# A change to a kernel

A Trainium2 kernel in raw Bass. Each change is traced through the code before it is run; then its result is given, and at the end why.

## The inputs

From the reference program:

~~~python
kernel_name = 'mk_flamingo_gated_d1_seqx_r8_75d11d'
~~~

The reference program's inputs, by name, type and shape:

~~~text
x: float32 [4, 512, 128]
ctx_1024: float32 [4, 77, 128]
mask_BxS2_bk0: bool [4, 77]
g_xattn: float32 [1]
g_ffn: float32 [1]
L0_xattn_W_Q: float32 [128, 128]
L0_xattn_b_Q: float32 [128]
L0_xattn_W_K: float32 [128, 128]
L0_xattn_b_K: float32 [128]
L0_xattn_W_V: float32 [128, 128]
L0_xattn_b_V: float32 [128]
L0_xattn_W_O: float32 [128, 128]
L0_xattn_b_O: float32 [128]
L0_ffn_Wr: float32 [128, 8]
L0_ffn_Wg: float32 [8, 128, 64]
L0_ffn_Wu: float32 [8, 128, 64]
L0_ffn_Wd: float32 [8, 64, 128]
L0_ffn_Sg: float32 [128, 128]
L0_ffn_Su: float32 [128, 128]
L0_ffn_Sd: float32 [128, 128]
L0_ffn_expert_bias: float32 [8]
~~~

## The kernel

This version passes the check below. Parts that the changes do not touch are left out, as marked.

~~~python
from contextlib import ExitStack
import concourse.bass as bass
from concourse import mybir
F32 = mybir.dt.float32
F32R = mybir.dt.float32r
U8 = mybir.dt.uint8
ALU = mybir.AluOpType
ACT = mybir.ActivationFunctionType
AX = mybir.AxisListType
P = 128
B = 4
S = 512
D = 128
NT = S // P
H = 16
DH = D // H
LK = 77
G = 4
HG = H // G
GR = HG * DH
TERMS = 3
KR = TERMS * GR
MR = 2 * HG
GK = HG * LK
HALF = 2 * GK
NC = 5
CH = 2 * NC
GS = 436
E = 8
FE = 64
EC = E * FE // P
FC = EC + 1
EPS = 1e-5
QB = 3
PR = 4
HR = 4
# ... lines 37 to 42 stand in the diff
def kx_parts(half, c):
    parts = []
    if P * c < GK:
        parts.append((2 * half, 2 * half * GS + P * c))
    if P * c + chunk_rows(c) > GK:
# ... lines 48 to 70 stand in the diff
            return stack.enter_context(nc.sbuf_tensor(name, shape, dt))
        def ps(name):
            return stack.enter_context(nc.psum_tensor(name, [P, 512], F32))
        def sem(name):
            return stack.enter_context(nc.semaphore(name))
# ... lines 76 to 85 stand in the diff
        WD = sb("WD", [P, FC, D])
        ID = sb("ID", [P, P])
        NEG_HALF = sb("NEG_HALF", [P, NT]); EULER = sb("EULER", [P, NT])
        RANK = sb("RANK", [P, E])
        WKX = sb("WKX", [D, G, TERMS, GR])
        WOG = sb("WOG", [D, D])
        BVB = sb("BVB", [D, P])
        BIAS = sb("BIAS", [P, D])
        SEL = sb("SEL", [LK, 3, LK], F32R)
# ... lines 95 to 107 stand in the diff
        CT = sb("CT", [D, B, 2, LK])
        ST1 = sb("ST1", [P, B, NT, 6]); MV1 = sb("MV1", [P, B, NT, 2])
        VE1 = sb("VE1", [P, B, NT]); RS1 = sb("RS1", [P, B, NT])
        XN = sb("XN", [P, 2, NT, D]); XNT = sb("XNT", [D, 2, S])
        QH = sb("QH", [D, 2, S], F32R); QL = sb("QL", [D, 2, S], F32R)
        QX = sb("QX", [KR + MR, QB, G, S], F32R)
        KF = sb("KF", [KR, 2, G, LK]); KS = sb("KS", [KR, 2, G, LK], F32R)
        KX = sb("KX", [KR + MR, QB, G * GS], F32R)
        VF = sb("VF", [LK, 2, 2, D // 2])
        VRH = sb("VRH", [LK, 2, 4, D // 2], F32R); VRL = sb("VRL", [LK, 2, 2, D // 2], F32R)
        VBD = sb("VBD", [P, QB, NC, 2, P])
        MX = sb("MX", [P, B, NT, H])
        MHL = sb("MHL", [P, B, NT, G, 2, HG], F32R)
        MT = sb("MT", [2 * H, 2, S], F32R)
        PROB = sb("PROB", [P, PR, S])
        LD = sb("LD", [P, S]); RD = sb("RD", [P, S])
        AT = sb("AT", [D, S])
        ST2 = sb("ST2", [P, B, NT, 6]); MV2 = sb("MV2", [P, B, NT, 2])
# ... lines 126 to 131 stand in the diff
        DM = sb("DM", [P, B, NT]); EX = sb("EX", [P, B, NT]); SM = sb("SM", [P, B, NT])
        W1 = sb("W1", [P, B, NT]); W2 = sb("W2", [P, B, NT])
        RA = sb("RA", [P, B, NT, E]); RB = sb("RB", [P, B, NT, E]); RW = sb("RW", [P, B, NT, E])
        RHL = sb("RHL", [P, B, NT, 2, E], F32R)
        RWT = sb("RWT", [2 * E, B, S], F32R)
        AR = sb("AR", [P, 2, S])
        SL, HID, OUT = XNT, PROB, XN
        dring = [ps("dring0"), ps("dring1")]
        sring = [ps("sring0"), ps("sring1")]
        acc = [ps("acc0"), ps("acc1")]
# ... lines 142 to 149 stand in the diff
        pool_step = sem("pool_step")
        const_ready = sem("const_ready")
        xb_ready = sem("xb_ready"); rs1_ready = sem("rs1_ready"); rs2_ready = sem("rs2_ready")
        ex_ready = sem("ex_ready"); wffn_ready = sem("wffn_ready")
        dve = sem("dve")
        prep = sem("prep")
        var1_ready = sem("var1_ready"); xn_ready = sem("xn_ready"); ql_ready = sem("ql_ready")
        ct_ready = sem("ct_ready"); ks_ready = sem("ks_ready"); vr_ready = sem("vr_ready")
        vbd_ready = sem("vbd_ready"); mhl_ready = sem("mhl_ready");
        bias_ready = sem("bias_ready")
        drained = sem("drained")
        at_ready = sem("at_ready"); x1_ready = sem("x1_ready"); var2_ready = sem("var2_ready")
# ... lines 162 to 167 stand in the diff
        x2h_ready = sem("x2h_ready"); rwt_ready = sem("rwt_ready"); silu_ready = sem("silu_ready")
        filled = sem("filled")
        t1_done = sem("t1_done"); q_done = sem("q_done"); bo_done = sem("bo_done")
# ... lines 171 to 178 stand in the diff
        def col(ap):
            return ap.rearrange("(p o) -> p o", o=1)
        def on_all(ap, n):
            return ap.rearrange("(o k) -> o k", o=1).to_broadcast([n, ap.shape[0]])
# ... lines 183 to 197 stand in the diff
                        sp.dma_start(QX[GR * term:GR * term + GR, b % QB, g, :].bitcast(F32),
                                     src[rows, b % 2, :].bitcast(F32)).then_inc(d_q[b], 16)
            def send_max(b):
                if b >= QB:
                    sp.wait_ge(s_done, CH * (b - QB + 1))
                sp.wait_ge(drained, DRAIN[("mt", b)] + 1)
# ... lines 204 to 214 stand in the diff
            sp.dma_start(WGU[:, 1, EC * P:], s_u).then_inc(d_ffn, 16)
            sp.dma_start(WD[:, 0:EC, :], w_d.rearrange("(c e) f d -> (e f) c d", c=EC)).then_inc(d_ffn, 16)
            sp.dma_start(WD[:, EC, :], s_d).then_inc(d_ffn, 16)
            sp.dma_start(WR[:], w_r).then_inc(d_ffn, 16)
            for b in range(B):
                if b + 2 < B:
                    send_q(b + 2)
# ... lines 222 to 229 left out
        def _(pool):
            steps = [0]
            def step(ins):
                steps[0] += 1
                ins.then_inc(pool_step, 1)
                pool.wait_ge(pool_step, steps[0])
            step(pool.memset(ID[:], 0.0))
            pool.affine_select(out=ID[:], in_=ID[:], compare_op=ALU.not_equal, fill=1.0, base=0,
# ... lines 238 to 261 stand in the diff
                    step(last)
            last.then_inc(const_ready, 1)
            def residual_bias(b):
# ... lines 265 to 273 stand in the diff
            pool.wait_ge(wffn_ready, 2)
            pool.tensor_tensor(WRX[:, 1], WR[:], WRX[:, 0].bitcast(F32), ALU.subtract).then_inc(wffn_ready, 1)
            pool.wait_ge(var1_ready, 4)
            rstd(MV1, VE1, RS1, 3, rs1_ready)
            pool.tensor_tensor(WGUL[:], WGU[:], WGUH[:].bitcast(F32), ALU.subtract).then_inc(wffn_ready, 1)
            pool.wait_ge(tanh_ready, 1)
            pool.tensor_scalar(WDG[:], WD[:], TG[:, 1:2], None, ALU.mult).then_inc(wffn_ready, 1)
            for b in range(B):
                if b + 1 < B:
                    residual_bias(b + 1)
                pool.wait_ge(var2_ready, b + 1)
                rstd(MV2, VE2, RS2, b, rs2_ready)
                pool.wait_ge(dm_ready, b + 1)
# ... lines 287 to 312 stand in the diff
                               MI[KR:KR + MR, :].unsqueeze(1).unsqueeze(3).to_broadcast([MR, G, HG, LK]),
                               ACT.Copy).then_inc(ind_ready, 1)
            def kx(b):
                act.wait_ge(ks_ready, b + 1)
                if b >= QB:
                    act.wait_ge(s_done, CH * (b - QB + 1))
                for h in range(HG):
                    act.activation(KX[0:KR, b % QB].rearrange("p (g c) -> p g c", g=G)[:, :, LK * h:LK * h + LK],
                                   KS[:, b % 2].bitcast(F32), ACT.Copy, scale=MK[:, h:h + 1]).then_inc(kx_ready, 1)
            def exp(b, i):
                n = CH * b + i
                rows = chunk_rows(i % NC)
# ... lines 325 to 328 left out
            def inverse(b, half):
# ... lines 330 to 332 left out
                act.activation(LD[num], acc[n % 2][den, :], ACT.Ln).then_inc(ln_ready, 1)
# ... lines 334 to 337 left out
            def x2h(b):
                act.wait_ge(t2_done, b + 1)
                act.activation(X2H[:, b], post[:], ACT.Copy).then_inc(x2h_ready, 1)
            def rwt(b):
# ... lines 342 to 356 stand in the diff
                        exp(b, i)
                    if i == 0 and b >= 1:
                        inverse(b - 1, 1)
                    if i == 0 and b + 2 < B:
                        xnt(b + 2)
                    if i == 1 and b + 2 < B:
                        qh(b + 2)
# ... lines 364 to 380 left out
        def _(v):
            steps = [0]
            def step(ins):
                steps[0] += 1
                ins.then_inc(dve, 1)
                v.wait_ge(dve, steps[0])
            def mark(ins):
                steps[0] += 1
                ins.then_inc(dve, 1)
                return steps[0]
            def stats(src, st, mv, b, ready):
# ... lines 392 to 394 left out
                for t in range(NT):
                    last = v.bn_aggr(mv[:, b, t], st[:, b, t])
                    if t < NT - 1:
                        mark(last)
                last.then_inc(ready, 1)
            def ln1_stats(b):
                v.wait_ge(d_x[b], 16)
                stats(X, ST1, MV1, b, var1_ready)
            def ln1_apply(b):
                v.wait_ge(rs1_ready, b + 1)
                if b >= 2:
                    v.wait_ge(t1_done, b - 1)
                for t in range(NT):
# ... lines 408 to 418 stand in the diff
            def keys_k(b):
                bank = full(("k", b))
                v.tensor_tensor(KF[:, b % 2], bank[0:KR, 0:GK].rearrange("p (g k) -> p g k", g=G),
                                BK[:].unsqueeze(2).to_broadcast([KR, G, LK]), ALU.add).then_inc(drained, 1)
                v.wait_ge(drained, DRAIN[("k", b)] + 1)
                if b >= 2:
                    v.wait_ge(kx_ready, HG * (b - 1))
                step(v.tensor_copy(KS[:, b % 2], KF[:, b % 2]))
                lo = slice(GR, 2 * GR)
                v.tensor_tensor(KS[lo, b % 2], KF[lo, b % 2], KS[lo, b % 2].bitcast(F32), ALU.subtract).then_inc(ks_ready, 1)
            def keys_v(b):
                bank = full(("v", b))
                v.tensor_scalar(VF[:, b % 2], bank[0:LK, 0:D].rearrange("p (a c) -> p a c", a=2), VE[:, b:b + 1], None, ALU.mult).then_inc(drained, 1)
                v.wait_ge(drained, DRAIN[("v", b)] + 1)
                if b >= 2:
                    v.wait_ge(filled, DRAIN[("vr", b - 2, 2)] + 1)
                mark(v.tensor_copy(VRH[:, b % 2, 0:4:3], VF[:, b % 2]))
                step(v.tensor_copy(VRH[:, b % 2, 1:3], VE[:, b:b + 1].unsqueeze(2).to_broadcast([LK, 2, D // 2])))
                v.tensor_tensor(VRL[:, b % 2], VF[:, b % 2], VRH[:, b % 2, 0:4:3].bitcast(F32), ALU.subtract).then_inc(vr_ready, 1)
            def keys_vr(b, i):
                bank = full(("vr", b, i))
                first, last = 2 * i, min(2 * i + 2, NC)
# ... lines 441 to 446 left out
            def maximum(b, n):
                bank = full(("mx", b, n))
                h0, h1 = MAXJ[n % 3]
                v.tensor_reduce(MX[:, b, n // 3, h0:h1], bank[:, 0:(h1 - h0) * LK].rearrange("p (h k) -> p h k", k=LK), AX.X, ALU.max).then_inc(drained, 1)
            def split_max(b):
                v.wait_ge(drained, DRAIN[("mx", b, 3 * NT - 1)] + 1)
                mx = MX[:, b].rearrange("p t (g r) -> p (t g) r", g=G)
                hl = MHL[:, b].rearrange("p t g m r -> p (t g) m r")
                step(v.tensor_scalar(hl[:, :, 0, :], mx, -1.0, None, ALU.mult))
# ... lines 456 to 463 stand in the diff
                num = slice(0, 64) if half == 0 else slice(64, P)
                v.wait_ge(rd_ready, n + 1)
                if b >= 1:
                    v.wait_ge(o_done, b)
                v.tensor_tensor(AT[num], acc[n % 2][num, :], RD[num], ALU.mult).then_inc(at_ready, 1)
            def residual(b):
                v.wait_ge(o_done, b + 1)
                v.wait_ge(xb_ready, b + 1)
                v.tensor_tensor(XR[:, b].rearrange("p t d -> p (t d)"), post[:], XR[:, b].rearrange("p t d -> p (t d)"), ALU.add).then_inc(x1_ready, 1)
# ... lines 473 to 505 left out
            def route_weights(b):
# ... lines 507 to 512 left out
                step(v.tensor_tensor(RW[:, b], RA[:, b], RB[:, b], ALU.add))
                step(v.tensor_copy(RHL[:, b, :, 0], RW[:, b]))
                v.tensor_tensor(RHL[:, b, :, 1], RW[:, b], RHL[:, b, :, 0].bitcast(F32), ALU.subtract).then_inc(rhl_ready, 1)
            def finish_rows(b):
                v.wait_ge(y_done, b + 1)
                if b >= 2:
# ... lines 519 to 561 stand in the diff
            v.wait_ge(tanh_ready, 1)
# ... lines 563 to 579 stand in the diff
                        for n in max_steps(i):
                            maximum(b + 1, n)
                    if i == 1 and b >= 1:
                        normalise(b - 1, 1)
                    if i == 2 and b + 2 < B:
                        ql(b + 2)
# ... lines 586 to 642 left out
        def _(pe):
            def drained_bank(use):
                n = DRAIN[use]
                if n >= 2:
                    pe.wait_ge(drained, n - 1)
# ... lines 648 to 668 stand in the diff
                last.then_inc(filled, 1)
            def keys_v(b):
                bank = drained_bank(("v", b))
                pe.matmul(bank[0:LK, 0:D], CT[:, b, 1], WV[:], start=True, stop=True).then_inc(filled, 1)
            def keys_vr(b, i):
                bank = drained_bank(("vr", b, i))
                pe.wait_ge(vr_ready, b + 1)
                sel = SEL[:].rearrange("p a k -> p (a k)")
                for c in range(2 * i, min(2 * i + 2, NC)):
                    at = P * c % LK
                    both = bank[:, 2 * P * (c - 2 * i):2 * P * (c - 2 * i + 1)]
                    pe.matmul(both, sel[:, at:at + P], VRH[:, b % 2].rearrange("p a n -> p (a n)"), start=True, stop=False)
                    last = pe.matmul(both.rearrange("p (q n) -> p q n", q=4)[:, 0:4:3], sel[:, at:at + P], VRL[:, b % 2],
                                     start=False, stop=True)
                last.then_inc(filled, 1)
            def maximum(b, n):
                bank = drained_bank(("mx", b, n))
                t = n // 3
                h0, h1 = MAXJ[n % 3]
                h = h0
                while h < h1:
                    g, end = h // HG, min(h1, (h // HG + 1) * HG)
                    at = GS * g + LK * (h - HG * g)
                    last = pe.matmul(bank[:, LK * (h - h0):LK * (end - h0)], QX[0:KR, b % QB, g, P * t:P * t + P],
                                     KX[0:KR, b % QB, at:at + LK * (end - h)], start=True, stop=True)
                    h = end
                last.then_inc(filled, 1)
            def max_rows(b):
                bank = drained_bank(("mt", b))
                pe.wait_ge(mhl_ready, b + 1)
                for t in range(NT):
                    last = pe.transpose(bank[0:2 * H, P * t:P * t + P], MHL[:, b, t].rearrange("p g m r -> p (g m r)").bitcast(F32), ID[:])
                last.then_inc(filled, 1)
            def scores(b, i):
                n = CH * b + i
                half, c = i // NC, i % NC
                rows = chunk_rows(c)
# ... lines 706 to 714 stand in the diff
                half, c = i // NC, i % NC
                rows = chunk_rows(c)
                if c == 0 and 2 * b + half >= 2:
                    pe.wait_ge(at_ready, 2 * b + half - 1)
                pe.wait_ge(exp_ready, n + 1)
                last = pe.matmul(acc[(2 * b + half) % 2][:], VBD[0:rows, b % QB, c, half], PROB[0:rows, n % PR],
                                 start=(c == 0), stop=(c == NC - 1))
                last.then_inc(pv_done, 1)
            def project(b):
# ... lines 724 to 726 left out
                for t in range(NT):
                    last = pe.matmul(post[:, D * t:D * t + D], AT[:, P * t:P * t + P], WOG[:], start=True, stop=True)
                last.then_inc(o_done, 1)
            def t2(b):
                pe.wait_ge(xn2_ready, NT * (b + 1))
                for t in range(NT):
                    last = pe.transpose(post[:, P * t:P * t + P], XN2[:, t], ID[:])
                last.then_inc(t2_done, 1)
            def logits(b):
# ... lines 736 to 738 left out
                for t in range(NT):
                    toks = slice(P * t, P * t + P)
                    at = 2 * E * t
                    pe.matmul(post[:, at:at + 2 * E], X2H[:, b, toks], WRX[:].rearrange("d m e -> d (m e)"), start=True, stop=False)
                    last = pe.matmul(post[:, at:at + E], X2L[:, b, toks], WRX[:, 0], start=False, stop=True)
# ... lines 744 to 773 left out
            def down(n):
                b, k = n // FC, n % FC
                c = CHUNK_ORDER[k]
                bank = (pre, post)[b % 2]
# ... lines 778 to 782 left out
                if k == 0 and b >= 2:
                    pe.wait_ge(out_ready, b - 1)
                for t in range(NT):
                    last = pe.matmul(bank[:, D * t:D * t + D], HID[:, n % HR, P * t:P * t + P], WDG[:, c],
# ... lines 787 to 822 stand in the diff
                    if b + 1 < B:
                        if i == 0:
                            pe.wait_ge(kx_ready, HG * (b + 2))
                            pe.wait_ge(d_q[b + 1], 16 * TERMS * G)
                        for n in max_steps(i):
                            maximum(b + 1, n)
# ... lines 829 to 866 left out
def kernel(**inputs):
# ... lines 868 to 870 left out
    names = ["x", "ctx_1024", "mask_BxS2_bk0", "g_xattn", "g_ffn",
             "L0_xattn_W_Q", "L0_xattn_b_Q", "L0_xattn_W_K", "L0_xattn_b_K", "L0_xattn_W_V", "L0_xattn_b_V",
             "L0_xattn_W_O", "L0_xattn_b_O", "L0_ffn_Wr", "L0_ffn_Wg", "L0_ffn_Wu", "L0_ffn_Wd",
             "L0_ffn_Sg", "L0_ffn_Su", "L0_ffn_Sd", "L0_ffn_expert_bias"]
    nc = bacc.Bacc("TRN2", target_bir_lowering=False, num_devices=1)
    arrays, args = {}, []
    for name in names:
# ... lines 878 to 885 stand in the diff
~~~

## The check

Each version is built for the chip and then run in the instruction-level simulator with its race detector on. The run must end, and the outputs must be finite and agree with the reference within bounds. A version can fail by a data race, a semaphore race, a deadlock, NaN or inf, wrong values, a read of memory that it has not written, or a refusal by the build. The simulator fills memory that was never written with NaN and refuses most reads of bytes that still belong to an earlier tile. The race detector takes semaphore waits and drains, with what follows from them, as order. Queue order serves between TensorE's matmuls and transposes, except in the row-tile case below; on another engine it does not order a compute instruction's write after an earlier compute instruction's read, whatever the distance. It also counts as data races, when nothing orders them, two engines on one PSUM bank and 32-partition quadrant, reads included; two matmuls from different row tiles of one tiling mode into one bank and quadrant; and two Pool instructions in which different Q7 cores both read or both write the same 16 partitions, the cores being counted from each operand's start partition. A wait on an engine's compute instruction covers its earlier compute instructions. Most reads of SBUF or PSUM bytes last written under another tensor's name are refused, padding included.

## Change 1, to the kernel above

~~~diff
--- before.py
+++ after.py
@@ -37,6 +37,7 @@
 LAG = 2
 LAST_ROUTE = 10
 MAX_STEPS = [2, 2, 2, 2, 1, 1, 2]
+EARLY_MAX = 4
 MAXJ = [(0, 6), (6, 12), (12, 16)]
 def chunk_rows(c):
     return min(P, HALF - P * c)
@@ -48,23 +49,24 @@
         parts.append((2 * half + 1, 2 * half * GS + P + P * c))
     return parts
 def drain_order():
-    def keys(b):
-        return [("k", b), ("v", b)] + [("vr", b, i) for i in range(3)]
-    def maxima(b):
-        return [("mx", b, i) for i in range(3 * NT)] + [("mt", b)]
-    order = [("ct", b) for b in range(B)] + keys(0) + keys(1) + maxima(0)
+    def repeats(b):
+        return [("vr", b, i) for i in range(3)]
+    def maxima(b, steps=range(3 * NT)):
+        return [("mx", b, n) for n in steps]
+    order = ([("k", 0), ("v", 0)] + maxima(0, range(EARLY_MAX)) + repeats(0) + maxima(0, range(EARLY_MAX, 3 * NT))
+             + [("k", 1), ("mt", 0), ("v", 1)] + repeats(1))
     for b in range(B):
         if b + 1 < B:
-            order += maxima(b + 1)
+            order += maxima(b + 1) + [("mt", b + 1)]
         if b + 2 < B:
-            order += keys(b + 2)
+            order += [("k", b + 2), ("v", b + 2)] + repeats(b + 2)
     ups = [("up", n) for n in range(FC * B)]
     return order + ups[:LAST_ROUTE] + [("rt",)] + ups[LAST_ROUTE:]
 def max_steps(i):
     return range(sum(MAX_STEPS[:i]), sum(MAX_STEPS[:i + 1]))
 DRAIN = {use: n for n, use in enumerate(drain_order())}
 CHUNK_ORDER = [FC - 1] + list(range(EC))
-def build(nc, x, ctx, mask, g_att, g_ffn, w_q, b_q, w_k, b_k, w_v, b_v, w_o, b_o,
+def build(nc, x, ctx, mask, mask_t, g_att, g_ffn, w_q, b_q, b_qx, w_k, b_k, w_v, b_v, w_o, b_o,
           w_r, w_g, w_u, w_d, s_g, s_u, s_d, e_bias, out):
     with ExitStack() as stack:
         def sb(name, shape, dt=F32):
@@ -76,10 +78,10 @@
         X = sb("X", [P, B, NT, D])
         XR = sb("XR", [P, B, NT, D])
         CTX = sb("CTX", [LK, B, D])
-        MASK8 = sb("MASK8", [LK, B, LK], U8)
+        MASK8 = sb("MASK8", [LK, B, LK], U8); MASKT = sb("MASKT", [LK, B], U8)
         WQ = sb("WQ", [D, D]); WK = sb("WK", [D, D]); WV = sb("WV", [D, D]); WO = sb("WO", [D, D])
         BQ = sb("BQ", [D, 1]); BV = sb("BV", [D, 1]); BO = sb("BO", [P, D])
-        BK = sb("BK", [KR, G])
+        BK = sb("BK", [KR, G]); BQX = sb("BQX", [KR, G])
         GATES = sb("GATES", [P, 2]); TG = sb("TG", [P, 2])
         WR = sb("WR", [D, E]); EB = sb("EB", [P, E])
         WGU = sb("WGU", [D, 2, FC * P])
@@ -95,13 +97,13 @@
         BD = sb("BD", [P, NC, H // 2, DH])
         MK = sb("MK", [KR, HG])
         MI = sb("MI", [P, HG])
+        MIH = sb("MIH", [2 * H, H])
         SELE0 = sb("SELE0", [2 * E, E])
         SELE = sb("SELE", [2 * E, E, FE], F32R)
         WGUH = sb("WGUH", [D, 2, FC * P], F32R); WGUL = sb("WGUL", [D, 2, FC * P], F32R)
         WRX = sb("WRX", [D, 2, E], F32R)
         WDG = sb("WDG", [P, FC, D])
-        INV = sb("INV", [LK, B, LK]); VAL = sb("VAL", [LK, B, LK])
-        MW = sb("MW", [LK, B, LK]); MW2 = sb("MW2", [LK, B, LK])
+        INV = sb("INV", [LK, B, LK]); RV = sb("RV", [LK, B])
         NV = sb("NV", [LK, B]); NV1 = sb("NV1", [LK, B]); RNV = sb("RNV", [LK, B])
         VC = sb("VC", [LK, B]); ALLM = sb("ALLM", [LK, B]); VE = sb("VE", [LK, B])
         AI = sb("AI", [LK, B, 2, LK])
@@ -126,6 +128,8 @@
         VE2 = sb("VE2", [P, B, NT]); RS2 = sb("RS2", [P, B, NT])
         XN2 = sb("XN2", [P, NT, D])
         X2H = sb("X2H", [D, B, S], F32R); X2L = sb("X2L", [D, B, S], F32R)
+        WQX = PROB[:, 0, 0:TERMS * D].rearrange("p (g j r) -> p g j r", g=G, j=TERMS)
+        IND = X2L[0:2 * H].rearrange("p b s -> p (b s)")[:, S:S + H * LK]
         LG = sb("LG", [P, B, NT, E]); LG2 = sb("LG2", [P, B, NT, E])
         EQ = sb("EQ", [P, B, 2, NT, E]); CA = sb("CA", [P, B, 2, NT, E]); OH = sb("OH", [P, B, 2, NT, E])
         M12 = sb("M12", [P, B, 2, NT]); RK = sb("RK", [P, B, 2, NT])
@@ -142,8 +146,9 @@
         pre = ps("pre")
         post = ps("post")
         d_x = [sem(f"d_x{b}") for b in range(B)]
-        d_ctx = sem("d_ctx"); d_att = sem("d_att"); d_ffn = sem("d_ffn")
-        d_wq = sem("d_wq"); d_wk = sem("d_wk"); d_wv = sem("d_wv"); d_gate = sem("d_gate"); d_ql = [sem(f"d_ql{b}") for b in range(B)]
+        d_mask = sem("d_mask"); d_ctx = sem("d_ctx"); d_att = sem("d_att"); d_ffn = sem("d_ffn")
+        d_wq = sem("d_wq"); d_wk = sem("d_wk"); d_wv = sem("d_wv"); d_gate = sem("d_gate"); d_bq = sem("d_bq"); d_bq1 = sem("d_bq1")
+        d_bk = sem("d_bk")
         d_q = [sem(f"d_q{b}") for b in range(B)]
         d_m = [sem(f"d_m{b}") for b in range(B)]
         d_out = [sem(f"d_out{b}") for b in range(B)]
@@ -162,6 +167,8 @@
         xn2_ready = sem("xn2_ready"); x2l_ready = sem("x2l_ready"); lg_ready = sem("lg_ready")
         dm_ready = sem("dm_ready"); rhl_ready = sem("rhl_ready")
         ar_ready = sem("ar_ready"); out_ready = sem("out_ready")
+        wqx_ready = sem("wqx_ready"); q0h_ready = sem("q0h_ready"); q0l_ready = sem("q0l_ready")
+        ct_done = sem("ct_done"); q0_done = sem("q0_done")
         tanh_ready = sem("tanh_ready"); ind_ready = sem("ind_ready")
         xnt_ready = sem("xnt_ready"); qh_ready = sem("qh_ready"); kx_ready = sem("kx_ready")
         exp_ready = sem("exp_ready"); ln_ready = sem("ln_ready"); rd_ready = sem("rd_ready")
@@ -171,8 +178,9 @@
         s_done = sem("s_done"); pv_done = sem("pv_done");
         o_done = sem("o_done"); t2_done = sem("t2_done"); lg_done = sem("lg_done"); rt_done = sem("rt_done")
         gate_done = sem("gate_done"); rw_done = sem("rw_done"); y_chunk = sem("y_chunk"); y_done = sem("y_done")
-        PREP_WK, PREP_SEL, PREP_MK, PREP_MI, PREP_WO, PREP_BVB, PREP_SELE = range(1, 8)
-        CONST_ID, CONST_PAD, CONST_POW, CONST_BD, CONST_RANK = 1, 2, 3, 4, 5
+        PREP_MK, PREP_MI, PREP_MIH, PREP_SELE0, PREP_SEL, PREP_SELE, PREP_AI, PREP_WO, PREP_BVB = range(1, 10)
+        CONST_ID, CONST_PAD, CONST_BD, CONST_RANK = 1, 2, 4, 5
+        Q0_BANK = [sring[0], sring[1], acc[0], acc[1]]
         block = stack.enter_context(nc.Block())
         def tok(ap, b):
             return ap.rearrange("b (p t) d -> b p t d", t=NT)[b]
@@ -183,15 +191,19 @@
         @block.sync
         def _(sp):
             sp.dma_start(X[:, 0], tok(x, 0)).then_inc(d_x[0], 16)
-            sp.dma_start(MASK8[:], mask.rearrange("(o b) k -> o b k", o=1).to_broadcast([LK, B, LK])).then_inc(d_ctx, 16)
+            sp.dma_start(MASK8[:], mask.rearrange("(o b) k -> o b k", o=1).to_broadcast([LK, B, LK])).then_inc(d_mask, 16)
+            sp.dma_start(MASKT[:], mask_t).then_inc(d_mask, 16)
             sp.dma_start(CTX[:], ctx.rearrange("b k d -> k b d")).then_inc(d_ctx, 16)
             sp.dma_start(X[:, 1], tok(x, 1)).then_inc(d_x[1], 16)
             sp.dma_start(WV[:], w_v).then_inc(d_wv, 16)
+            sp.dma_start(BQ[:], col(b_q)).then_inc(d_bq1, 16)
+            sp.dma_start(X[:, 2], tok(x, 2)).then_inc(d_x[2], 16)
+            sp.dma_start(X[:, 3], tok(x, 3)).then_inc(d_x[3], 16)
             def send_q(b):
                 if b >= QB:
                     sp.wait_ge(s_done, CH * (b - QB + 1))
-                sp.wait_ge(qh_ready, b + 1)
-                sp.wait_ge(ql_ready, b + 1)
+                sp.wait_ge(qh_ready, b)
+                sp.wait_ge(ql_ready, b)
                 for g in range(G):
                     rows = slice(GR * g, GR * g + GR)
                     for term, src in enumerate((QH, QH, QL)):
@@ -204,11 +216,7 @@
                 for g in range(G):
                     sp.dma_start(QX[KR:KR + MR, b % QB, g, :].bitcast(F32),
                                  MT[MR * g:MR * g + MR, b % 2, :].bitcast(F32)).then_inc(d_m[b], 16)
-            send_q(0)
-            sp.dma_start(X[:, 2], tok(x, 2)).then_inc(d_x[2], 16)
             send_q(1)
-            sp.dma_start(X[:, 3], tok(x, 3)).then_inc(d_x[3], 16)
-            send_max(0)
             sp.dma_start(WGU[:, 0, 0:EC * P].rearrange("d (e f) -> d e f", e=E), w_g.rearrange("e d f -> d e f")).then_inc(d_ffn, 16)
             sp.dma_start(WGU[:, 1, 0:EC * P].rearrange("d (e f) -> d e f", e=E), w_u.rearrange("e d f -> d e f")).then_inc(d_ffn, 16)
             sp.dma_start(WGU[:, 0, EC * P:], s_g).then_inc(d_ffn, 16)
@@ -238,24 +246,28 @@
                                pattern=[[-1, P]], channel_multiplier=1).then_inc(const_ready, 1)
             step(pool.memset(NEG_HALF[:], -0.5))
             step(pool.memset(EULER[:], 2.718281828459045))
-            pad = KX[:].rearrange("p s (g c) -> p (s g) c", g=G)[:, :, GK:GS]
-            pool.memset(pad.bitcast(F32), 0.0).then_inc(const_ready, 1)
+            for term in range(TERMS):
+                pool.dma_start(BK[GR * term:GR * term + GR, :], b_k).then_inc(d_bk, 16)
             def rstd(mv, ve, rs, b, ready):
                 step(pool.tensor_scalar(ve[:, b], mv[:, b, :, 1], EPS, None, ALU.add))
                 pool.tensor_tensor(rs[:, b], ve[:, b], NEG_HALF[:], ALU.pow).then_inc(ready, 1)
             pool.wait_ge(var1_ready, 1)
             rstd(MV1, VE1, RS1, 0, rs1_ready)
-            pool.dma_start(WO[:], w_o).then_inc(d_att, 16)
-            pool.dma_start(BV[:], col(b_v)).then_inc(d_att, 16)
-            pool.dma_start(BO[:], on_all(b_o, P)).then_inc(d_att, 16)
-            pool.dma_start(EB[:], on_all(e_bias, P)).then_inc(d_att, 16)
+            pad = KX[:].rearrange("p s (g c) -> p (s g) c", g=G)[:, :, GK:GS]
+            pool.memset(pad.bitcast(F32), 0.0).then_inc(const_ready, 1)
+            pool.wait_ge(var1_ready, 2)
+            rstd(MV1, VE1, RS1, 1, rs1_ready)
             step(pool.memset(BD[:], 1.0))
             step(pool.affine_select(out=BD[:], in_=BD[:], compare_op=ALU.is_ge, fill=0.0, base=0,
                                     pattern=[[P, NC], [-LK, H // 2], [0, DH]], channel_multiplier=1))
             pool.affine_select(out=BD[:], in_=BD[:], compare_op=ALU.is_ge, fill=0.0, base=LK - 1,
                                pattern=[[-P, NC], [LK, H // 2], [0, DH]], channel_multiplier=-1).then_inc(const_ready, 2)
-            pool.wait_ge(var1_ready, 2)
-            rstd(MV1, VE1, RS1, 1, rs1_ready)
+            pool.dma_start(GATES[:, 0:1], on_all(g_att, P)).then_inc(d_gate, 16)
+            pool.dma_start(GATES[:, 1:2], on_all(g_ffn, P)).then_inc(d_gate, 16)
+            pool.dma_start(WO[:], w_o).then_inc(d_att, 16)
+            pool.dma_start(BV[:], col(b_v)).then_inc(d_att, 16)
+            pool.dma_start(BO[:], on_all(b_o, P)).then_inc(d_att, 16)
+            pool.dma_start(EB[:], on_all(e_bias, P)).then_inc(d_att, 16)
             for e in range(E):
                 last = pool.memset(RANK[:, e:e + 1], float(E - e))
                 if e < E - 1:
@@ -265,9 +277,9 @@
                 pool.wait_ge(d_x[b], 16)
                 pool.wait_ge(bias_ready, 1)
                 pool.tensor_tensor(XR[:, b], X[:, b], BIAS[:].unsqueeze(1).to_broadcast([P, NT, D]), ALU.add).then_inc(xb_ready, 1)
-            residual_bias(0)
             pool.wait_ge(var1_ready, 3)
             rstd(MV1, VE1, RS1, 2, rs1_ready)
+            residual_bias(0)
             pool.wait_ge(d_ffn, 16 * 7)
             pool.tensor_copy(WGUH[:], WGU[:]).then_inc(wffn_ready, 1)
             pool.tensor_copy(WRX[:, 0], WR[:]).then_inc(wffn_ready, 1)
@@ -287,26 +299,35 @@
                 pool.tensor_tensor(EX[:, b], EULER[:], DM[:, b], ALU.pow).then_inc(ex_ready, 1)
         @block.scalar
         def _(act):
-            act.dma_start(GATES[:, 0:1], on_all(g_att, P)).then_inc(d_gate, 16)
-            act.dma_start(GATES[:, 1:2], on_all(g_ffn, P)).then_inc(d_gate, 16)
             act.dma_start(WQ[:], w_q).then_inc(d_wq, 16)
-            act.dma_start(BQ[:], col(b_q)).then_inc(d_wq, 16)
             act.dma_start(WK[:], w_k).then_inc(d_wk, 16)
             for term in range(TERMS):
-                act.dma_start(BK[GR * term:GR * term + GR, :], b_k).then_inc(d_wk, 16)
-            act.wait_ge(d_gate, 32)
-            act.activation(TG[:], GATES[:], ACT.Tanh).then_inc(tanh_ready, 1)
+                act.dma_start(BQX[GR * term:GR * term + GR, :], b_qx).then_inc(d_bq, 16)
             nc.scalar.preload_act_table_set("natural_log_exp_and_others")
+            def repeated(wx, w):
+                return act.activation(wx, w[:].rearrange("p (g r) -> p g r", g=G).unsqueeze(2).to_broadcast([D, G, TERMS, GR]), ACT.Copy)
+            act.wait_ge(d_wq, 16)
+            repeated(WQX, WQ).then_inc(wqx_ready, 1)
+            act.wait_ge(d_wk, 16)
+            repeated(WKX[:], WK).then_inc(wqx_ready, 1)
             def xnt(b):
                 act.wait_ge(t1_done, b + 1)
-                if b >= 2:
-                    act.wait_ge(q_done, b - 1)
+                if b == 2:
+                    act.wait_ge(q0_done, G)
+                if b == 3:
+                    act.wait_ge(q_done, 1)
                 act.activation(XNT[:, b % 2], pre[:], ACT.Copy).then_inc(xnt_ready, 1)
             def qh(b):
-                act.wait_ge(q_done, b + 1)
-                if b >= 2:
+                act.wait_ge(q_done, b)
+                if b >= 3:
                     act.wait_ge(d_q[b - 2], 16 * TERMS * G)
                 act.activation(QH[:, b % 2], pre[:], ACT.Identity, bias=BQ[:]).then_inc(qh_ready, 1)
+            def first_context(pair):
+                act.wait_ge(ct_done, pair + 1)
+                act.activation(CT[:, 2 * pair:2 * pair + 2].rearrange("p b a k -> p (b a k)"), post[:, 0:4 * LK], ACT.Copy).then_inc(ct_ready, 1)
+            def first_queries(g):
+                act.wait_ge(q0_done, g + 1)
+                act.activation(QX[0:KR, 0, g], Q0_BANK[g][0:KR, :], ACT.Identity, bias=BQX[:, g:g + 1]).then_inc(q0h_ready, 1)
             def indicator(s):
                 act.activation(KX[KR:KR + MR, s].rearrange("p (g c) -> p g c", g=G)[:, :, 0:GK]
                                .rearrange("p g (h k) -> p g h k", h=HG),
@@ -342,15 +363,26 @@
                 act.wait_ge(rt_done, b + 1)
                 act.activation(RWT[:, b], post[0:2 * E, :], ACT.Copy).then_inc(rwt_ready, 1)
             xnt(0)
-            qh(0)
-            act.wait_ge(prep, PREP_MI)
-            indicator(0)
+            first_context(0)
+            act.wait_ge(d_bq, 48)
+            first_queries(0)
+            first_queries(1)
+            kx(0)
+            first_queries(2)
+            first_queries(3)
+            first_context(1)
             xnt(1)
+            act.wait_ge(d_bq1, 16)
             qh(1)
-            kx(0)
+            act.wait_ge(prep, PREP_MIH)
+            act.activation(IND.rearrange("p (h k) -> p h k", h=H), MIH[:].unsqueeze(2).to_broadcast([2 * H, H, LK]), ACT.Copy).then_inc(ind_ready, 1)
             indicator(1)
+            act.wait_ge(d_gate, 32)
+            act.activation(TG[:], GATES[:], ACT.Tanh).then_inc(tanh_ready, 1)
+            nc.scalar.preload_act_table_set("natural_log_exp_and_others")
             kx(1)
             indicator(2)
+            indicator(0)
             for b in range(B):
                 for i in range(CH + LAG):
                     if i < CH:
@@ -408,11 +440,16 @@
                     v.tensor_scalar(XN[:, b % 2, t], X[:, b, t], MV1[:, b, t, 0:1], RS1[:, b, t:t + 1],
                                     ALU.subtract, ALU.mult).then_inc(xn_ready, 1)
             def ql(b):
-                v.wait_ge(q_done, b + 1)
-                v.wait_ge(qh_ready, b + 1)
-                if b >= 2:
+                v.wait_ge(q_done, b)
+                v.wait_ge(qh_ready, b)
+                if b >= 3:
                     v.wait_ge(d_q[b - 2], 16 * TERMS * G)
                 v.scalar_tensor_tensor(QL[:, b % 2], pre[:], BQ[:], QH[:, b % 2].bitcast(F32), ALU.add, ALU.subtract).then_inc(ql_ready, 1)
+            def first_queries(g):
+                lo = slice(2 * GR, KR)
+                v.wait_ge(q0h_ready, g + 1)
+                v.scalar_tensor_tensor(QX[lo, 0, g], Q0_BANK[g][lo, :], BQX[lo, g:g + 1], QX[lo, 0, g].bitcast(F32),
+                                       ALU.add, ALU.subtract).then_inc(q0l_ready, 1)
             def full(use):
                 v.wait_ge(filled, DRAIN[use] + 1)
                 return dring[DRAIN[use] % 2]
@@ -456,8 +493,10 @@
                 v.scalar_tensor_tensor(hl[:, :, 1, :], mx, -1.0, hl[:, :, 0, :].bitcast(F32), ALU.mult, ALU.subtract).then_inc(mhl_ready, 1)
             def max_rows(b):
                 bank = full(("mt", b))
-                if b >= 2:
-                    v.wait_ge(d_m[b - 2], 16 * G)
+                if b == 2:
+                    v.wait_ge(s_done, CH)
+                if b == 3:
+                    v.wait_ge(d_m[1], 16 * G)
                 v.tensor_copy(MT[:, b % 2], bank[0:2 * H, :]).then_inc(drained, 1)
             def normalise(b, half):
                 n = 2 * b + half
@@ -519,43 +558,56 @@
                     v.wait_ge(d_out[b - 2], 16)
                 bank = (pre, post)[b % 2]
                 v.tensor_tensor(OUT[:, b % 2].rearrange("p t d -> p (t d)"), bank[:], XR[:, b].rearrange("p t d -> p (t d)"), ALU.add).then_inc(out_ready, 1)
-            ln1_stats(0)
             v.wait_ge(const_ready, CONST_ID)
-            v.wait_ge(d_ctx, 32)
-            step(v.tensor_copy(INV[:], MASK8[:]))
-            mark(v.tensor_reduce(NV[:], INV[:], AX.X, ALU.add))
-            ident = ID[0:LK, 0:LK].unsqueeze(1).to_broadcast([LK, B, LK])
-            step(v.tensor_tensor(VAL[:], INV[:], ident, ALU.mult))
-            ln1_apply(0)
-            mark(v.tensor_reduce(VC[:], VAL[:], AX.X, ALU.add))
-            step(v.tensor_scalar(NV1[:], NV[:], -1.0, float(LK), ALU.mult, ALU.add))
-            step(v.tensor_scalar(ALLM[:], NV1[:], 0.0, None, ALU.is_equal))
-            step(v.tensor_scalar(NV1[:], NV1[:], 1.0, None, ALU.max))
-            step(v.reciprocal(RNV[:], NV1[:]))
-            step(v.tensor_scalar(VC[:], VC[:], -1.0, 1.0, ALU.mult, ALU.add))
-            mark(v.tensor_tensor(VE[:], VC[:], ALLM[:], ALU.add))
-            step(v.tensor_tensor(MW[:], INV[:], RNV[:].unsqueeze(2).to_broadcast([LK, B, LK]), ALU.mult))
-            step(v.tensor_tensor(MW2[:], MW[:], ident, ALU.add))
-            mark(v.tensor_copy(AI[:, :, 1], ident))
-            step(v.tensor_tensor(AI[:, :, 0], MW2[:], VC[:].unsqueeze(2).to_broadcast([LK, B, LK]), ALU.mult))
-            v.wait_ge(d_wk, 64)
-            v.tensor_copy(WKX[:], WK[:].rearrange("p (g r) -> p g r", g=G).unsqueeze(2).to_broadcast([D, G, TERMS, GR])).then_inc(prep, 1)
-            v.tensor_copy(SEL[:], ID[0:LK, 0:LK].unsqueeze(1).to_broadcast([LK, 3, LK])).then_inc(prep, 1)
             v.tensor_reduce(MK[:], ID[0:KR, 0:KR].rearrange("p (j h d) -> p h j d", j=TERMS, h=HG), AX.XY, ALU.add).then_inc(prep, 1)
             v.tensor_reduce(MI[KR:KR + MR], ID[KR:KR + MR, KR:KR + MR].rearrange("p (j h) -> p h j", h=HG), AX.X, ALU.add).then_inc(prep, 1)
-            ql(0)
+            v.tensor_reduce(MIH[:].rearrange("p (g h) -> p g h", g=G), ID[0:2 * H, 0:2 * H].rearrange("p (g j h) -> p g h j", g=G, j=2), AX.X, ALU.add).then_inc(prep, 1)
+            v.tensor_reduce(SELE0[:], ID[0:2 * E, 0:2 * E].rearrange("p (j e) -> p e j", j=2), AX.X, ALU.add).then_inc(prep, 1)
+            v.tensor_copy(SEL[:], ID[0:LK, 0:LK].unsqueeze(1).to_broadcast([LK, 3, LK])).then_inc(prep, 1)
+            v.wait_ge(prep, PREP_SELE0)
+            v.tensor_copy(SELE[:], SELE0[:].unsqueeze(2).to_broadcast([2 * E, E, FE])).then_inc(prep, 1)
+            ln1_stats(0)
+            v.wait_ge(d_mask, 32)
+            mark(v.tensor_scalar(VC[:], MASKT[:], -1.0, 1.0, ALU.mult, ALU.add))
+            step(v.tensor_copy(INV[:], MASK8[:]))
+            step(v.tensor_reduce(NV[:], INV[:], AX.X, ALU.add))
+            step(v.tensor_scalar(NV1[:], NV[:], -1.0, float(LK), ALU.mult, ALU.add))
+            ln1_apply(0)
+            mark(v.tensor_scalar(ALLM[:], NV1[:], 0.0, None, ALU.is_equal))
+            step(v.tensor_scalar(NV1[:], NV1[:], 1.0, None, ALU.max))
+            ident = ID[0:LK, 0:LK].unsqueeze(1).to_broadcast([LK, B, LK])
+            mark(v.tensor_copy(AI[:, :, 1], ident))
+            step(v.reciprocal(RNV[:], NV1[:]))
+            step(v.tensor_tensor(RV[:], RNV[:], VC[:], ALU.mult))
+            for b in range(B):
+                mark_a = mark(v.scalar_tensor_tensor(AI[:, b, 0], ID[0:LK, 0:LK], VC[:, b:b + 1], ID[0:LK, 0:LK], ALU.mult, ALU.mult))
+            v.wait_ge(dve, mark_a)
+            for b in range(B):
+                v.scalar_tensor_tensor(AI[:, b, 0], INV[:, b], RV[:, b:b + 1], AI[:, b, 0], ALU.mult, ALU.add).then_inc(prep if b == B - 1 else dve, 1)
+                if b < B - 1:
+                    steps[0] += 1
+            mark(v.tensor_tensor(VE[:], VC[:], ALLM[:], ALU.add))
             ln1_stats(1)
-            for b in range(B):
-                bank = full(("ct", b))
-                v.tensor_copy(CT[:, b].rearrange("p a k -> p (a k)"), bank[:, 0:2 * LK]).then_inc(drained, 1)
+            first_queries(0)
+            v.wait_ge(d_bk, 48)
+            keys_k(0)
+            first_queries(1)
+            keys_v(0)
             ln1_apply(1)
-            keys_k(0)
-            keys_v(0)
+            first_queries(2)
+            first_queries(3)
+            for n in range(EARLY_MAX):
+                maximum(0, n)
             v.wait_ge(const_ready, CONST_BD)
             for i in range(3):
                 keys_vr(0, i)
-            ql(1)
+            for n in range(EARLY_MAX, 3 * NT):
+                maximum(0, n)
+                if n == EARLY_MAX:
+                    ql(1)
+            split_max(0)
             keys_k(1)
+            max_rows(0)
             keys_v(1)
             for i in range(3):
                 keys_vr(1, i)
@@ -563,17 +615,10 @@
             v.wait_ge(d_att, 64)
             v.tensor_scalar(WOG[:], WO[:], TG[:, 0:1], None, ALU.mult).then_inc(prep, 1)
             v.tensor_copy(BVB[:], BV[:].to_broadcast([D, P])).then_inc(prep, 1)
-            v.tensor_reduce(SELE0[:], ID[0:2 * E, 0:2 * E].rearrange("p (j e) -> p e j", j=2), AX.X, ALU.add).then_inc(prep, 1)
-            v.wait_ge(prep, PREP_SELE)
-            mark_sele = mark(v.tensor_copy(SELE[:], SELE0[:].unsqueeze(2).to_broadcast([2 * E, E, FE])))
-            for n in range(3 * NT):
-                maximum(0, n)
-            split_max(0)
+            ln1_stats(2)
+            ln1_apply(2)
             v.wait_ge(bo_done, 1)
             v.scalar_tensor_tensor(BIAS[:], BO[:], TG[:, 0:1], post[:, 0:D], ALU.mult, ALU.add).then_inc(bias_ready, 1)
-            max_rows(0)
-            ln1_stats(2)
-            ln1_apply(2)
             for b in range(B):
                 for i in range(CH + LAG):
                     if b + 1 < B:
@@ -648,21 +693,29 @@
                 return dring[n % 2]
             def t1(b):
                 pe.wait_ge(xn_ready, NT * (b + 1))
-                if b >= 1:
-                    pe.wait_ge(qh_ready, b)
-                    pe.wait_ge(ql_ready, b)
+                if b == 1:
+                    pe.wait_ge(xnt_ready, 1)
+                if b >= 2:
+                    pe.wait_ge(qh_ready, b - 1)
+                    pe.wait_ge(ql_ready, b - 1)
                 for t in range(NT):
                     last = pe.transpose(pre[:, P * t:P * t + P], XN[:, b % 2, t], ID[:])
                 last.then_inc(t1_done, 1)
             def q(b):
                 pe.wait_ge(xnt_ready, b + 1)
                 pe.matmul(pre[:], WQ[:], XNT[:, b % 2], start=True, stop=True).then_inc(q_done, 1)
-            def context(b):
-                bank = drained_bank(("ct", b))
-                pe.matmul(bank[:, 0:2 * LK], CTX[:, b], AI[:, b].rearrange("p a k -> p (a k)"), start=True, stop=True).then_inc(filled, 1)
+            def context(pair):
+                if pair > 0:
+                    pe.wait_ge(ct_ready, pair)
+                for b in (2 * pair, 2 * pair + 1):
+                    at = 2 * LK * (b - 2 * pair)
+                    last = pe.matmul(post[:, at:at + 2 * LK], CTX[:, b], AI[:, b].rearrange("p a k -> p (a k)"), start=True, stop=True)
+                last.then_inc(ct_done, 1)
+            def first_queries(g):
+                pe.matmul(Q0_BANK[g][0:KR, :], WQX[:, g].rearrange("p j r -> p (j r)"), XNT[:, 0], start=True, stop=True).then_inc(q0_done, 1)
             def keys_k(b):
                 bank = drained_bank(("k", b))
-                pe.wait_ge(drained, DRAIN[("ct", b)] + 1)
+                pe.wait_ge(ct_ready, b // 2 + 1)
                 for g in range(G):
                     last = pe.matmul(bank[0:KR, LK * g:LK * g + LK], WKX[:, g].rearrange("p a r -> p (a r)"), CT[:, b, 0],
                                      start=True, stop=True)
@@ -706,9 +759,13 @@
                 if n >= 2:
                     pe.wait_ge(exp_ready, n - 1)
                 parts = kx_parts(half, c)
+                depth = KR if b == 0 else KR + MR
                 for k, (g, at) in enumerate(parts):
-                    last = pe.matmul(sring[n % 2][0:rows, :], KX[:, b % QB, at:at + rows], QX[:, b % QB, g],
-                                     start=(k == 0), stop=(k == len(parts) - 1))
+                    last = pe.matmul(sring[n % 2][0:rows, :], KX[0:depth, b % QB, at:at + rows], QX[0:depth, b % QB, g],
+                                     start=(k == 0), stop=(b > 0 and k == len(parts) - 1))
+                if b == 0:
+                    at = half * HALF + P * c
+                    last = pe.matmul(sring[n % 2][0:rows, :], IND[:, at:at + rows], MT[:, 0], start=False, stop=True)
                 last.then_inc(s_done, 1)
             def weigh(b, i):
                 n = CH * b + i
@@ -787,36 +844,46 @@
                                      start=(k == 0 and t == 0), stop=(k == FC - 1 and t == NT - 1), skip_group_check=True)
                 last.then_inc(y_done if k == FC - 1 else y_chunk, 1)
             pe.wait_ge(const_ready, CONST_ID)
-            pe.wait_ge(d_wq, 32)
             t1(0)
-            q(0)
-            pe.wait_ge(d_ctx, 32)
-            pe.wait_ge(prep, PREP_MI)
-            for b in range(B):
-                context(b)
-            t1(1)
-            q(1)
+            pe.wait_ge(d_ctx, 16)
+            pe.wait_ge(prep, PREP_AI)
+            context(0)
+            pe.wait_ge(wqx_ready, 1)
+            pe.wait_ge(xnt_ready, 1)
+            first_queries(0)
+            pe.wait_ge(wqx_ready, 2)
             keys_k(0)
+            first_queries(1)
             pe.wait_ge(d_wv, 16)
             keys_v(0)
+            first_queries(2)
+            first_queries(3)
+            context(1)
+            t1(1)
+            pe.wait_ge(d_wq, 16)
+            q(1)
+            pe.wait_ge(kx_ready, HG)
+            pe.wait_ge(q0l_ready, G)
+            for n in range(EARLY_MAX):
+                maximum(0, n)
             for i in range(3):
                 keys_vr(0, i)
+            for n in range(EARLY_MAX, 3 * NT):
+                maximum(0, n)
             keys_k(1)
+            max_rows(0)
             keys_v(1)
             for i in range(3):
                 keys_vr(1, i)
             pe.wait_ge(prep, PREP_BVB)
+            pe.wait_ge(ct_ready, 2)
             pe.matmul(post[:, 0:D], BVB[:], WOG[:], start=True, stop=True).then_inc(bo_done, 1)
-            for n in range(3 * NT):
-                if n == 0:
-                    pe.wait_ge(kx_ready, HG)
-                    pe.wait_ge(d_q[0], 16 * TERMS * G)
-                maximum(0, n)
-            max_rows(0)
-            pe.wait_ge(ind_ready, QB)
+            pe.wait_ge(drained, DRAIN[("mt", 0)] + 1)
+            pe.wait_ge(ind_ready, QB + 1)
             pe.wait_ge(const_ready, CONST_PAD)
             for b in range(B):
-                pe.wait_ge(d_m[b], 16 * G)
+                if b > 0:
+                    pe.wait_ge(d_m[b], 16 * G)
                 for i in range(CH + LAG):
                     if i < CH:
                         scores(b, i)
@@ -878,8 +945,14 @@
         a = np.ascontiguousarray(inputs[name])
         if name == "L0_xattn_b_K":
             a = np.ascontiguousarray(a.reshape(G, GR).T)
-        arrays[f"in_{name}"] = a
-        args.append(nc.dram_tensor(f"in_{name}", a.shape, mybir.dt.from_np(a.dtype), kind="ExternalInput").ap())
+        views = [a]
+        if name == "mask_BxS2_bk0":
+            views.append(np.ascontiguousarray(a.T))
+        if name == "L0_xattn_b_Q":
+            views.append(np.ascontiguousarray(a.reshape(G, GR).T))
+        for i, a in enumerate(views):
+            arrays[f"in{i}_{name}"] = a
+            args.append(nc.dram_tensor(f"in{i}_{name}", a.shape, mybir.dt.from_np(a.dtype), kind="ExternalInput").ap())
     result = nc.dram_tensor("out_0", (B, S, D), F32, kind="ExternalOutput").ap()
     build(nc, *args, result)
     return run_bass_kernel_spmd(nc, [arrays], core_ids=[0]).results[0]["out_0"]
~~~

### Trace

1. Hunks in order.
- Constants and `drain_order()`: adds `EARLY_MAX = 4`, removes the `ct` uses, interleaves maxima of batch 0 with `vr`, and moves `mt` between `k` and `v` of batch 1.
- Arguments and SBUF: `mask_t`, `b_qx`; `MASKT`, `BQX`, `MIH`, `RV` new; `VAL`, `MW`, `MW2` gone; `WQX` is a view of `PROB`, `IND` a view of `X2L`.
- Semaphores: `d_mask`, `d_bq`, `d_bq1`, `d_bk`, `wqx_ready`, `q0h_ready`, `q0l_ready`, `ct_done`, `q0_done`; `PREP_*` renumbered; `Q0_BANK`.
- SP: earlier loads of `X`, shifted waits in `send_q`, no `send_q(0)` or `send_max(0)`.
- Pool: DMAs of `BK` and the gates, `pad` after the first `rstd`, reordered rstd and bias.
- ACT: `repeated`, `first_context`, `first_queries`, `IND`, a new prologue.
- DVE: `first_queries`, a rewritten mask chain, reordered maxima.
- PE: `context(pair)`, `first_queries`, depth and `IND` matmul in `scores`, a new prologue.
- Host: transposed views of mask and query bias.

2. Drain order. The list gives k0=0, v0=1, mx0..3=2..5, vr=6..8, mx4..11=9..16, k1=17, mt0=18, v1=19, vr=20..22. PE issues `keys_k(0)`, `keys_v(0)`, four maxima, three `keys_vr(0)`, eight maxima, `keys_k(1)`, `max_rows(0)`, `keys_v(1)`, `keys_vr(1)`. DVE drains in the same sequence; `split_max(0)` sits before `keys_k(1)` and waits only for use 16. No cycle shows. The steady loop's tail is partly left out.

3. Prologue handshakes. PE `context(0)` waits `prep` 7; ACT `first_context(0)` waits `ct_done` 1; PE `keys_k(0)` waits `ct_ready` 1. ACT `kx(0)` sits between `first_queries(1)` and `(2)` and waits `ks_ready` 1, which DVE gives after `first_queries(0)`, which needs only `q0h_ready` 1. DVE `ln1_apply(1)` needs `rs1_ready` 2, and Pool gives it after `var1_ready` 2, earlier on DVE. No deadlock. `ind_ready` 4 equals IND plus three indicators.

4. `prep` numbering. DVE increments: MK 1, MI 2, MIH 3, SELE0 4, SEL 5, SELE 6, last AI 7, WOG 8, BVB 9. `range(1, 10)` in the listed name order agrees. `const_ready`: ID 1, pad 2, BD +2 = 4, RANK 5; agrees.

5. `WQX` = `PROB[:, 0, 0:384]`, and 4*3*32 = 384. ACT writes it, PE waits `wqx_ready` 1 and reads it; the first `exp` overwrites slot 0 only after scores, which PE issues later than all four `first_queries`. The name is the same tensor, so the read is legal. Closed.

6. `IND` covers columns 512..1743 of 2048 in partitions 0..31 of `X2L`; 16*77 = 1232. Row order (g j h) from `MIH` matches `MT`, whose rows are (g m r). The chunk starts at `half * HALF + P * c`, so head order agrees with `kx_parts`. Both stationary operands start at partition 0, so the row tile is not moved. `MT[:, 0]` is protected by `v.wait_ge(s_done, CH)` for b=2. With depth 96 for b=0, the unwritten rows 96..103 of `QX` slot 0 are not read.

7. `Q0_BANK`. ACT reads each bank, then DVE reads partitions 64..95 after `q0h_ready`. Would PE overwrite them early? PE waits `q0l_ready` 4 before the maxima, and scores come later still. One PSUM and one SBUF tensor input, so the operands are legal. `context(1)` waits `ct_ready` 1 before rewriting `post`, and the bias matmul waits `ct_ready` 2. Closed.

8. The mask chain on DVE, line by line. `mark` increments `dve` without waiting; `step` waits after its own instruction.
- `mark(... VC ... MASKT ...)`, `step(INV)`: the wait covers both.
- `step(NV)`, `step(NV1 = LK - NV)`: completed.
- `ln1_apply(0)`: separate data.
- `mark(v.tensor_scalar(ALLM[:], NV1[:], 0.0, None, ALU.is_equal))` reads `NV1`.
- `step(v.tensor_scalar(NV1[:], NV1[:], 1.0, None, ALU.max))` writes `NV1`.
Does anything stand between the read and the write? The wait inside this `step` follows the write, and the `mark` before it has no wait. In the earlier version the ALLM line was a `step`, so its completion was awaited first. Now the write of `NV1` follows an unfinished read on one DVE queue.

9. Is queue order enough there? The check says that queue order serves between TensorE instructions only, and on another engine does not order a write after an earlier read, whatever the distance. The Trainium skill's Vector engine page describes a pipeline drain between ops, yet warns that it does not make same-engine dependencies safe without a semaphore, and that a next op not held starts earlier. Both instructions use the same `[LK, B]` bytes, start at partition 0 and have no semaphore edge. This is a data race on `NV1`, on every schedule, since program order alone creates it.

10. Remainder of the chain. `mark(AI[:, :, 1])` writes a part no one else writes. `step(RNV)` and `step(RV)` are awaited. The first loop writes `AI[:, b, 0]` and `v.wait_ge(dve, mark_a)` covers all four before the in-place add. `mark(VE)` reads `ALLM`, long since covered by a step; `keys_v(0)` reads `VE` after `keys_k(0)` has run a `step`, so it is covered too. `SELE` waits `prep` 4 before reading `SELE0`. Only the `NV1` pair is open.

11. Elsewhere. `KX` pad is written before PE's `CONST_PAD` wait. `xnt(2)` waits `q0_done` 4, and `xnt(3)` waits `q_done` 1, matching the new counts. `BK` is awaited by `d_bk` 48 and `BQX` by `d_bq` 48 on ACT, then passed through `q0h_ready` to DVE. No refusal of an operand is seen.

12. Weighing. The aliases, counts and banks close. One fault stands: `ALLM` reads `NV1` under `mark` and the next instruction overwrites `NV1` with no wait. The values would probably come out right, but the race detector should report the pair early in the run. The forecast is a data race.

Verdict before the run: it fails with a data race (chance of passing: 6 in 100).

### Result

The version passed the check.

## Why change 1 passed

A near version deadlocked:

~~~text
DeadlockException: Deadlock detected!
simulate(): machine quiescent with 12 timeline(s) still parked — deadlock:
  Core 0: DVE is stuck at I-835 (TensorCopy, kernel.py:498): d_m0 (Sem119) is 0 and must be >= 64. Nothing found on this core adds to it.
  Core 0: PE is stuck at I-1628 (Matmult, kernel.py:723): drained (Sem145) is 53 and must be >= 54. DVE I-835 (TensorCopy, kernel.py:498) would add 1, but DVE is stuck at it; 39 more instructions would add to it.
[cut]
~~~

From that version to this one:

~~~diff
--- before.py
+++ after.py
@@ -494,6 +494,8 @@
             def max_rows(b):
                 bank = full(("mt", b))
-                if b >= 2:
-                    v.wait_ge(d_m[b - 2], 16 * G)
+                if b == 2:
+                    v.wait_ge(s_done, CH)
+                if b == 3:
+                    v.wait_ge(d_m[1], 16 * G)
                 v.tensor_copy(MT[:, b % 2], bank[0:2 * H, :]).then_inc(drained, 1)
             def normalise(b, half):
~~~

The place that broke in the near version is the reuse of `MT`, which has two slots chosen by `b % 2`. Batch 0 sends no maxima by DMA any more: `send_max(0)` is gone, and the PE reads the slot directly with `IND[:, at:at + rows], MT[:, 0]`. `max_rows(2)` overwrites that slot, so it must wait for those matmuls.

`if b == 2:` with `v.wait_ge(s_done, CH)` does this. `last.then_inc(s_done, 1)` follows the `MT` matmul in each of batch 0's ten `scores`, so `s_done` 10 covers the last read. For b = 3 the reader of slot 1 is still the DMA of `send_max(1)`; its four transfers bring `d_m[1]` to 64, which is `16 * G`.

The near version kept `v.wait_ge(d_m[b - 2], 16 * G)` for both. Its message says `d_m0` is 0, must be 64, and nothing adds to it. The PE then needs `drained` 54 and sees 53: `("mt", 2)` has index 53, so its drain would make 54. The waiting PE instruction is likely `keys_v(3)`, use 55, which needs `n - 1` = 54. The deciding rule comes from the code and the message: a wait needs an increment that still exists.

On a chip. No chip run of this version is shown, and a pass in the simulator leaves that open.

The trace in hindsight. Step 9 went wrong. It took `mark(v.tensor_scalar(ALLM[:], NV1[:], 0.0, None, ALU.is_equal))` followed by the in-place `NV1` maximum as a race certain to be reported. The read and the write do lack a wait between them, as step 8 traced, and the check's wording would make that a race; the run reported none. No message explains the difference, so the reason stays open. The printed code shows no hidden order.

Step 9 also leaned on the Vector page too far. Its measured stale cases are reads after writes; it reports no write overtaking an earlier read. It does say, as step 9 did, that a next op that is not held starts before the pipe empties. Steps 10 and 12 repeat the claim.

Step 6 did reach the deciding line, `v.wait_ge(s_done, CH)`, but in one sentence, without noting that the old `d_m[0]` wait would have lost its only source when `send_max(0)` was removed, and without b = 3.

To carry over. When a change replaces a DMA reader of a buffer slot with a matmul for one batch only, find the wait that guards the slot's reuse and check, batch by batch, that it covers that batch's reader and that the count is still produced.
